# A change to a kernel

A Trainium2 kernel in raw Bass. Each change is traced through the code before it is run; then its result is given, and at the end why.

## The inputs

The reference program's inputs, by name, type and shape:

~~~text
x: float32 [8, 1024, 512]
ctx_512: float32 [8, 64, 256]
g_xattn: float32 [1]
g_ffn: float32 [1]
L0_xattn_Wq: float32 [512, 512]
L0_xattn_bq: float32 [512]
L0_xattn_Wk: float32 [256, 512]
L0_xattn_bk: float32 [512]
L0_xattn_Wv: float32 [256, 512]
L0_xattn_bv: float32 [512]
L0_xattn_Wo: float32 [512, 512]
L0_xattn_bo: float32 [512]
L0_ffn_ternary_weight: int32 [512, 512]
L0_ffn_bias: float32 [512]
L0_ffn_act_scale: float32 []
~~~

## The kernel

This version passes the check below. Parts that the changes do not touch are left out, as marked.

~~~python
from contextlib import ExitStack
import concourse.bass as bass
from concourse import mybir
P = 128
D = 512
HEADS = 16
DK = D // HEADS
B, L, KEYS, DI = 8, 1024, 64, 256
GT = 512
T = GT // P
G = B * L // GT
GPB = L // GT
C = D // P
HPC = P // DK
PAIRS = HEADS // 2
CI = DI // P
VW = 2 * DK + 2
WSCALE = 16.0
PSCALE_LN = 6 * 0.6931471805599453
# ... lines 20 to 25 left out
HALF = P // 2
F32 = mybir.dt.float32
F16 = mybir.dt.float16
# ... lines 29 to 36 left out
LAST_PARTS = ((0, 2), (2, 3), (3, 4))
def has(g):
    return not isinstance(g, int) or 0 <= g < G
def build(nc, x, ctx_in, g_x, g_f, wq, bq, wk, bk, wv, bv, wo, bo, wt, bias, act_scale, out):
    x_g = x.rearrange("b (g p t) d -> (b g) p t d", g=GPB, p=P)
    out_g = out.rearrange("b (g p t) d -> (b g) p t d", g=GPB, p=P)
    with ExitStack() as ctx:
        def sb(name, shape, dt):
            return ctx.enter_context(nc.sbuf_tensor(name, shape, dt))
        def sem(name):
            return ctx.enter_context(nc.semaphore(name))
        ps_score = ctx.enter_context(nc.psum_tensor("ps_score", [P, 2, 1024], F32))
        ps_proj = ctx.enter_context(nc.psum_tensor("ps_proj", [P, 2, 512], F32))
        ps_tr = ctx.enter_context(nc.psum_tensor("ps_tr", [P, 2, 512], F32))
        x_in = sb("x_in", [P, 2, T, D], F32)
        res = sb("res", [P, 2, T, D], F32)
        xn = sb("xn", [P, 2, D], F32)
        xn_hilo = sb("xn_hilo", [P, T, 2, D], F16)
        xnT = sb("xnT", [P, 2, T, 2, C, P], F16)
# ... lines 56 to 63 left out
        att = sb("att", [P, T, D], F32)
        att_hilo = sb("att_hilo", [P, T - 1, 2, D], F16)
# ... lines 66 to 72 left out
        rstd1 = sb("rstd1", [P, 2, T], F32)
        nb1 = sb("nb1", [P, 2, T], F32)
# ... lines 75 to 83 left out
        wo_hi = sb("wo_hi", [P, C, D], F16)
        wo_lo = sb("wo_lo", [P, C, D], F16)
        wt_T = sb("wt_T", [P, C, D], BF16)
# ... lines 87 to 90 left out
        selector = sb("selector", [P, C, 2, KEYS], F16)
        own_half = sb("own_half", [P, 2], F32)
        v2_hi = sb("v2_hi", [P, B // 2, D], F16)
        v2_lo = sb("v2_lo", [P, B // 2, D], F16)
        vb_hi2 = sb("vb_hi", [P, 2, PAIRS, VW], F16)
        vb_lo2 = sb("vb_lo", [P, 2, PAIRS, VW], F16)
        vb_hi, vb_lo = ([block_[:, bank, :, :] for bank in range(2)] for block_ in (vb_hi2, vb_lo2))
        ident = sb("ident", [P, P], F32)
        identb = sb("identb", [P, P], BF16)
# ... lines 100 to 106 stand in the diff
        gate = sb("gate", [P, 2], F32)
        consts = sb("consts", [P, 4], F32)
        wq32 = y[:, :, :]
        wo32 = att[:, :, :]
        wk32 = pT_lo[:, 0:4, :].bitcast(F32).rearrange("p a b -> p (a b)").rearrange("p (k n) -> p k n", k=CI)
# ... lines 112 to 118 stand in the diff
        x_loaded = [sem("x_loaded0"), sem("x_loaded1")]
        res_loaded = [sem("res_loaded0"), sem("res_loaded1")]
        out_stored = [sem("out_stored0"), sem("out_stored1")]
        ctx_loaded, wk_loaded, wv_loaded, wq_loaded, wo_loaded, wt_loaded = (
            sem(n) for n in ("ctx_loaded", "wk_loaded", "wv_loaded", "wq_loaded", "wo_loaded", "wt_loaded"))
        x0_loaded = [sem("x0_loaded0"), sem("x0_loaded1")]
        bqk_loaded, small_loaded = sem("bqk_loaded"), sem("small_loaded")
# ... lines 126 to 132 stand in the diff
        wk_hi_ready, wk_ready, wv_hi_ready, wv_ready = (
            sem(n) for n in ("wk_hi_ready", "wk_ready", "wv_hi_ready", "wv_ready"))
        split_seen = sem("split_seen")
        stats_seen, rounded_seen = sem("stats_seen"), sem("rounded_seen")
        ctx_transposed, ctxT_hi_ready, ctxT_ready = (
            sem(n) for n in ("ctx_transposed", "ctxT_hi_ready", "ctxT_ready"))
        kv_projected, kv_hi_ready, kv_split = (sem(n) for n in ("kv_projected", "kv_hi_ready", "kv_split"))
        wtb_ready, wt_transposed, wt_ready = (sem(n) for n in ("wtb_ready", "wt_transposed", "wt_ready"))
        biases_ready, bias_ready = sem("biases_ready"), sem("bias_ready")
        st1_done, mv1_done, ve1_done, rstd1_done, ln1_done = (
            sem(n) for n in ("st1_done", "mv1_done", "ve1_done", "rstd1_done", "ln1_done"))
        xn_ready, xn_hi_ready, xn_split, xnT_ready = (
            sem(n) for n in ("xn_ready", "xn_hi_ready", "xn_split", "xnT_ready"))
        q_projected, qT_hi_ready, qT_ready = (sem(n) for n in ("q_projected", "qT_hi_ready", "qT_ready"))
# ... lines 147 to 161 left out
        x1_biased, ffn_done, out_ready = sem("x1_biased"), sem("ffn_done"), sem("out_ready")
        yqT_last = sem("yqT_last")
# ... lines 164 to 166 left out
        def y_bank(g, t):
            return score_bank(t) if g == G0 else ps_tr[:, 1 - t % 2, :]
        def ffn_bank(g, t):
            if g == G0:
                return score_bank(t)
            if g == G1:
                return y_bank(g, t) if t >= 2 else ps_proj[:, t % 2, :]
            return ps_proj[:, t % 2, :] if t > 0 else ps_tr[:, 1, :]
        def att_rows(s, t):
# ... lines 176 to 181 stand in the diff
            for s in range(1, LAST_STEP + 1):
                step(s, s // 2, s % 2, s // 2 % 2)
# ... lines 184 to 189 stand in the diff
                         .rearrange("(r p) n -> p r n", p=P)).then_inc(ctx_loaded, 16)
            sp.dma_start(wk32, wk.rearrange("(k p) n -> p k n", p=P)).then_inc(wk_loaded, 16)
            sp.dma_start(bqk_c[:, 0, :], bq).then_inc(bqk_loaded, 16)
            sp.dma_start(bqk_c[:, 1, :], bk).then_inc(bqk_loaded, 16)
# ... lines 194 to 201 stand in the diff
                             (bias_b[:, :], bias.rearrange("(a b) -> a b", a=1).partition_broadcast(P))):
                sp.dma_start(dst, src).then_inc(small_loaded, 16)
            for slot in range(2):
                sp.sem_inc(out_stored[slot], 16)
            def transpose_xn(g, slot, halves=(0, 1)):
                for n in halves:
                    sp.wait_ge(xn_split, T * g + 2 * n + 2)
                    sp.sem_inc(split_seen, 1)
                    tiles = slice(2 * n, 2 * n + 2)
                    sp.dma_start(xnT[:, slot, tiles, :, :, :].rearrange("p t h c n -> p (t h c) n"),
                                 xn_hilo[:, tiles, :, :].rearrange("p t h d -> p (t h d)"),
                                 transpose=True).then_inc(xnT_ready, 16)
            def transpose_yq(g, n):
                sp.wait_ge(yq_ready, 2 * g + n + 1)
                sp.sem_inc(split_seen, 1)
                tiles = slice(2 * n, 2 * n + 2)
                sp.dma_start(yqT[:, tiles, :, :].rearrange("p t c n -> p (t c) n"),
                             yq[:, tiles, :].rearrange("p t d -> p (t d)"), transpose=True).then_inc(yqT_ready[n], 16)
            def place_values(b, bank):
                rows = slice(b % 2 * KEYS, (b % 2 + 1) * KEYS)
                for dst, src in ((vb_hi[bank], v2_hi), (vb_lo[bank], v2_lo)):
                    for h in range(2):
# ... lines 224 to 231 stand in the diff
                                 transpose=True).then_inc(attT_landed[t - 1], 16)
            def step(s, b, slot, bank):
                if has(s - 1) and has(s + 3):
                    sp.wait_ge(xn_ready, T * (s + 2))
                    sp.dma_start(x_in[:, 1 - slot, :, :], x_g[s + 3]).then_inc(x_loaded[1 - slot], 16)
                if has(s):
                    sp.wait_ge(out_stored[slot], 16 * (b + 1))
                    sp.dma_start(res[:, slot, :, :], x_g[s]).then_inc(res_loaded[slot], 16)
                if slot == 0 and has(s - 1):
                    sp.wait_ge(pv_done, T * (s - 1))
                    place_values(b, bank)
                if has(s + 2):
                    transpose_xn(s + 2, slot)
                if has(s - 1):
                    for n in range(2):
                        transpose_yq(s - 1, n)
                transpose_att(s)
# ... lines 249 to 256 stand in the diff
            transpose_xn(1, 1)
            sp.wait_ge(xn_ready, 2 * T)
            sp.dma_start(x_in[:, 1, :, :], x_g[3]).then_inc(x_loaded[1], 16)
# ... lines 260 to 266 stand in the diff
            sp.dma_start(res[:, 1, :, :], x_g[G1]).then_inc(res_loaded[1], 16)
            transpose_yq(G0, 0)
# ... lines 269 to 276 left out
            sp.dma_start(out_g[G0], res[:, 0, :, :]).then_inc(out_stored[0], 16)
            for n, (first, last) in enumerate(LAST_PARTS):
                sp.wait_ge(out_ready, T * G1 + last)
                sp.dma_start(out_g[G1][:, first:last, :], res[:, 1, first:last, :]).then_inc(out_stored[1], 16)
# ... lines 281 to 283 left out
        def _(pe):
            def split_mm(dst, pairs, k0, k1):
                for n, (lhsT, rhs) in enumerate(pairs):
                    last = pe.matmul(dst, lhsT, rhs, start=k0 and n == 0, stop=k1 and n == len(pairs) - 1)
                return last
            def project_q(g, s, slot, c, ks=range(C)):
# ... lines 290 to 299 left out
                cs = slice(c * P, (c + 1) * P)
# ... lines 301 to 346 left out
            def apply_v(s, b, bank, t, pairs=range(PAIRS)):
                if t >= 2:
                    pe.wait_ge(att_ready, T * s + t - 1)
                elif pairs[0] == 0:
                    pe.wait_ge(p_hi_ready, C * s + t + 3)
                if t == 0 and pairs[0] == 0:
                    pe.wait_ge(p_ready, (C - 1) * (s + 1))
                    pe.wait_ge(vb_ready, 64 * (b + 1))
                if t == 0 and pairs[-1] == PAIRS - 1:
                    pe.wait_ge(p_hi_ready, C * (s + 1))
                    pe.wait_ge(p_last_ready, s + 1)
                ts = slice(t * P, (t + 1) * P)
                for p in pairs:
                    col = (p // 4) * 512 + (p % 4) * VW
                    dst = ps_score[:, t % 2, col:col + VW]
                    pe.matmul(dst, pT_hi[:, p, ts], vb_hi[bank][:, p, :], start=True, stop=False)
                    pe.matmul(dst, pT_hi[:, p, ts], vb_lo[bank][:, p, :], start=False, stop=False)
                    last = pe.matmul(dst, pT_lo[:, p, ts], vb_hi[bank][:, p, :], start=False, stop=True)
                if pairs[-1] == PAIRS - 1:
                    last.then_inc(pv_done, 1)
            def transpose_att(s, t):
                if t >= 2:
                    pe.wait_ge(attT_ready, attT_count(s, t - 2))
                else:
                    pe.wait_ge(maxT_ready, s + 1)
                    if s == G1:
                        pe.wait_ge(att_split, (T - 1) * G1)
                    elif has(s - 1):
                        pe.wait_ge(y_rounded, T * s)
                pe.wait_ge(att_ready, T * s + t + 1)
                for c in range(C):
                    last = pe.transpose(ps_tr[:, t % 2, c * P:(c + 1) * P], att[:, t, c * P:(c + 1) * P], ident[:, :])
                last.then_inc(att_transposed, 1)
            def project_out(g, s, t, ks=range(C)):
                if t >= 2:
                    pe.wait_ge(x1_ready, T * g + t - 1)
                elif g == G1:
                    pe.wait_ge(x1_ready, T * G0 + t + 3)
# ... lines 385 to 391 stand in the diff
                    pe.wait_ge(attT_landed[t - 1], 16 * (g + 1))
                for k in ks:
                    last = split_mm(ps_proj[:, t % 2, :],
                                    ((attT[:, t, 0, k, :], wo_hi[:, k, :]), (attT[:, t, 0, k, :], wo_lo[:, k, :]),
                                     (attT[:, t, 1, k, :], wo_hi[:, k, :])), k == 0, k == C - 1)
# ... lines 397 to 417 left out
            def step(s, b, slot, bank):
# ... lines 419 to 437 left out
                for t in range(T):
                    if t == 2:
                        transpose_att(s, 0)
                    if t == 0:
                        apply_v(s, b, bank, 0, range(0, PAIRS - 2))
                    feed_forward(s - 1, s, t)
                    apply_v(s, b, bank, t, range(PAIRS - 2 if t == 0 else 0, PAIRS))
            pe.wait_ge(masks_ready, 2)
            pe.wait_ge(ctx_loaded, 16)
            for k in range(CI):
                for r in range(C):
# ... lines 449 to 498 stand in the diff
            project_q(1, 0, 1, 0, second)
            transpose_max(0)
# ... lines 501 to 506 left out
            score(0, 0, 0, 3)
            project_kv(C + 1)
# ... lines 509 to 527 stand in the diff
            project_out(G0, G1, 0, range(0, 2))
            score_for_max(G1, B1, 1, 2)
# ... lines 530 to 555 left out
        def _(act):
            def copy(dst, src, scale=1.0):
                return nc.scalar.activation(dst, src, ACT.Copy, scale=scale)
            def normalise(g, slot, t):
                if t == 0:
                    act.wait_ge(ln1_done, g + 1)
                n = T * g + t - 1
                if not isinstance(n, int) or n > 0:
                    act.wait_ge(xn_split, n)
                nc.scalar.activation(xn[:, t % 2, :], x_in[:, slot, t, :], ACT.Identity, scale=rstd1[:, slot, t:t + 1],
                                     bias=nb1[:, slot, t:t + 1]).then_inc(xn_ready, 1)
            def high_xn(g, t):
                if t == 0 and has(g - 1):
                    act.wait_ge(xnT_ready, 32 * g)
                act.wait_ge(xn_ready, T * g + t + 1)
                copy(xn_hilo[:, t, 0, :], xn[:, t % 2, :]).then_inc(xn_hi_ready, 1)
            def high_qT(g, c):
                act.wait_ge(q_projected, C * g + c + 1)
                nc.scalar.activation(qT_hi[:, g % 2, c, :], ps_proj[:, c % 2, :], ACT.Identity,
                                     bias=bqk16[:, 0, c:c + 1]).then_inc(qT_hi_ready, 1)
# ... lines 576 to 578 left out
            def probabilities(s, c):
# ... lines 580 to 587 left out
                nc.scalar.activation(p32[:, c % 2, :], ps_score[:, c % 2, :], ACT.Exp, scale=SM_SCALE,
                                     bias=PSCALE_LN).then_inc(p32_ready, 1)
# ... lines 590 to 595 left out
            def scaled_norm2(g, slot, t):
# ... lines 597 to 607 left out
                nc.scalar.activation(y_bank(g, t), res[:, slot, t, :], ACT.Identity, scale=a2[:, t:t + 1],
                                     bias=nb2[:, t:t + 1]).then_inc(y_ready, 1)
            def high_attT(s, t):
                act.wait_ge(att_transposed, attT_count(s, t))
                copy(attT[:, t, 0, :, :], ps_tr[:, t % 2, :].rearrange("p (c n) -> p c n", c=C)).then_inc(attT_hi_ready, 1)
            def high_att(s, t):
                if has(s - 1):
                    act.wait_ge(attT_landed[t - 1], 16 * s)
                act.wait_ge(att_ready, T * s + t + 1)
                copy(att_hilo[:, t - 1, 0, :], att_rows(s, t)).then_inc(att_hi_ready, 1)
            def high_attention(s):
                high_attT(s, 0)
                for t in range(1, T):
                    high_att(s, t)
            def step(s, b, slot, bank):
# ... lines 623 to 649 left out
                high_qT(s + 1, 3)
                high_attention(s)
            def high_kv(n):
                act.wait_ge(kv_projected, n + 1)
                if n < C:
                    nc.scalar.activation(kT_hi[:, n, :], kv_bank(n), ACT.Identity,
                                         bias=bqk16[:, 1, n:n + 1]).then_inc(kv_hi_ready, 1)
                else:
# ... lines 658 to 681 stand in the diff
            high_kv(C)
# ... lines 683 to 689 stand in the diff
            act.wait_ge(wtb_ready, 1)
            probabilities(0, 0)
            probabilities(0, 1)
            high_qT(1, 1)
# ... lines 694 to 696 left out
            high_qT(1, 2)
            high_kv(C + 2)
# ... lines 699 to 716 stand in the diff
                probabilities(G1, c)
            for t in range(T):
                deviation2(G0, 0, t)
            for t in range(2):
                high_attT(G1, t)
            scaled_norm2(G0, 0, 0)
            scaled_norm2(G0, 0, 1)
            for t in range(2, T):
                high_attT(G1, t)
# ... lines 726 to 735 left out
        def _(dve):
            V = nc.vector
            links = [0]
            def link(ins):
                links[0] += 1
                ins.then_inc(chain, 1)
                dve.wait_ge(chain, links[0])
            def variance(g):
                dve.wait_ge(st1_done, T * (g + 1))
                dve.sem_inc(stats_seen, 1)
                for t in range(T):
                    V.bn_aggr(mv1[:, t, :], st1[:, t, :]).then_inc(mv1_done, 1)
                dve.wait_ge(mv1_done, T * (g + 1))
                V.tensor_scalar(ve1[:, :], mv1[:, :, 1], EPS, None, ALU.add).then_inc(ve1_done, 1)
            def stats1(b1, slot, t):
                if t == 0:
                    dve.wait_ge(x_loaded[slot], 16 * b1)
                V.bn_stats(st1[:, t, :], x_in[:, slot, t, :]).then_inc(st1_done, 1)
# ... lines 754 to 762 left out
            def low_qT(g, c):
                dve.wait_ge(qT_hi_ready, C * g + c + 1)
                V.scalar_tensor_tensor(out=qT_lo[:, g % 2, c, :], in0=ps_proj[:, c % 2, :],
                                       scalar=bqk16[:, 0, c:c + 1], in1=qT_hi[:, g % 2, c, :], op0=ALU.add, op1=ALU.subtract).then_inc(qT_ready, 1)
# ... lines 767 to 784 left out
            def shift2(g, n):
# ... lines 786 to 789 left out
                tiles = slice(2 * n, 2 * n + 2)
# ... lines 791 to 795 left out
            def add_ffn(g, slot, t):
                dve.wait_ge(x1_biased, T * g + t + 1)
                dve.wait_ge(ffn_done, T * g + t + 1)
                V.scalar_tensor_tensor(out=res[:, slot, t, :], in0=ffn_bank(g, t), scalar=consts[:, 3:4],
                                       in1=res[:, slot, t, :], op0=ALU.mult, op1=ALU.add).then_inc(out_ready, 1)
            def divide(s, t):
                dve.wait_ge(pv_done, T * s + t + 1)
                heads = (ps_score[:, t % 2, :].rearrange("p (n w) -> p n w", n=2)[:, :, 0:4 * VW]
                         .rearrange("p n (h e) -> p n h e", e=DK + 1))
                den = rden[:, t, :].rearrange("p (n h) -> p n h", n=2)
                V.reciprocal(den, heads[:, :, :, DK]).then_inc(rden_ready, 1)
                dve.wait_ge(rden_ready, T * s + t + 1)
                if s != G1:
# ... lines 809 to 815 stand in the diff
                        dve.wait_ge(att_split, (T - 1) * s + 1)
                V.tensor_tensor(att_rows(s, t).rearrange("p (n h d) -> p n h d", n=2, d=DK), heads[:, :, :, 0:DK],
                                den.unsqueeze(3).broadcast_to([P, 2, 8, DK]), ALU.mult).then_inc(att_ready, 1)
            def low_attT(s, t):
                dve.wait_ge(attT_hi_ready, attT_count(s, t))
                V.tensor_tensor(attT[:, t, 1, :, :], ps_tr[:, t % 2, :].rearrange("p (c n) -> p c n", c=C),
                                attT[:, t, 0, :, :], ALU.subtract).then_inc(attT_ready, 1)
            def low_att(s, t):
                dve.wait_ge(att_hi_ready, (T - 1) * s + t)
                V.tensor_tensor(att_hilo[:, t - 1, 1, :], att_rows(s, t), att_hilo[:, t - 1, 0, :],
                                ALU.subtract).then_inc(att_split, 1)
            def step(s, b, slot, bank):
# ... lines 828 to 873 left out
            def low_kv(n):
                dve.wait_ge(kv_hi_ready, n + 1)
                if n < C:
                    V.scalar_tensor_tensor(out=kT_lo[:, n, :], in0=kv_bank(n), scalar=bqk16[:, 1, n:n + 1],
                                           in1=kT_hi[:, n, :], op0=ALU.add, op1=ALU.subtract).then_inc(kv_split, 1)
                else:
                    V.tensor_tensor(v2_lo[:, n - C, :], kv_bank(n), v2_hi[:, n - C, :],
                                    ALU.subtract).then_inc(kv_split, 1)
# ... lines 882 to 885 left out
            def low_weight(dst, src32, src_hi):
                return V.scalar_tensor_tensor(out=dst, in0=src32, scalar=WSCALE, in1=src_hi,
                                              op0=ALU.mult, op1=ALU.subtract)
# ... lines 889 to 891 left out
            variance(0)
            shift1(0, 0)
            dve.wait_ge(wk_loaded, 16)
            V.tensor_scalar(wk_hi, wk32, WSCALE, None, ALU.mult).then_inc(wk_hi_ready, 1)
            dve.wait_ge(ctxT_hi_ready, 1)
            V.tensor_tensor(ctxT_lo, ps_score[:, 0, :].rearrange("p (k n) -> p k n", k=CI), ctxT_hi,
                            ALU.subtract).then_inc(ctxT_ready, 1)
            dve.wait_ge(wk_hi_ready, 1)
# ... lines 900 to 931 stand in the diff
            low_qT(1, 0)
            for t in range(T):
                stats1(2, 0, t)
            variance(2)
            low_qT(1, 1)
            dve.wait_ge(gates_ready, 1)
            link(V.tensor_scalar(consts[:, 0:1], gate[:, 0:1], 1.0 / SSCALE, None, ALU.mult))
# ... lines 939 to 967 stand in the diff
                add_attention(g, slot, t)
                mean2(g, t)
            def variance2_last(n):
                first, last = LAST_PARTS[n]
                dve.wait_ge(sq2_done, T * G1 + last)
                V.tensor_scalar(ve2[:, first:last], sq2[:, first:last], 1.0 / D, EPS,
                                ALU.mult, ALU.add).then_inc(ve2_done, 1)
            def shift2_last(n):
                first, last = LAST_PARTS[n]
                dve.wait_ge(rstd2_done, 2 * G1 + n + 1)
                V.tensor_scalar(a2[:, first:last], rstd2[:, first:last], consts[:, 2:3], None,
                                ALU.mult).then_inc(a2_done, 1)
# ... lines 980 to 1028 left out
        def _(pool):
            gp = nc.gpsimd
            def rsqrt1(g, slot):
                pool.wait_ge(ve1_done, g + 1)
                gp.tensor_tensor(rstd1[:, slot, :], ve1[:, :], half[:, :], ALU.pow).then_inc(rstd1_done, 1)
            def rsqrt2(g, n):
                pool.wait_ge(ve2_done, 2 * g + n + 1)
                tiles = slice(2 * n, 2 * n + 2)
                gp.tensor_tensor(rstd2[:, tiles], ve2[:, tiles], half[:, tiles], ALU.pow).then_inc(rstd2_done, 1)
            def low_xn(g, t):
                pool.wait_ge(xn_hi_ready, T * g + t + 1)
                gp.tensor_tensor(xn_hilo[:, t, 1, :], xn[:, t % 2, :], xn_hilo[:, t, 0, :],
                                 ALU.subtract).then_inc(xn_split, 1)
            def clip_y(g, n):
                pool.wait_ge(y_rounded, T * g + 2 * n + 2)
                pool.sem_inc(rounded_seen, 1)
                tiles = yq[:, 2 * n:2 * n + 2, :].rearrange("p t d -> p (t d)")
# ... lines 1046 to 1051 left out
            def bias_x(s, b, slot, t):
                if t == 0:
                    pool.wait_ge(res_loaded[slot], 16 * (b + 1))
                gp.tensor_tensor(res[:, slot, t, :], res[:, slot, t, :], bo_b[:, :], ALU.add).then_inc(res_biased, 1)
# ... lines 1056 to 1058 left out
            def step(s, b, slot, bank):
                if has(s + 2):
                    low_xn(s + 2, 0)
                    low_xn(s + 2, 1)
                    low_xn(s + 2, 2)
                rsqrt2(s - 1, 0)
                if has(s + 2):
                    low_xn(s + 2, 3)
                rsqrt2(s - 1, 1)
                low_p(s, 0)
                clip_y(s - 1, 0)
                low_p(s, 1)
                low_p(s, 2)
                clip_y(s - 1, 1)
                pool.wait_ge(p_last_ready, s + 1)
                for t in range(T):
                    bias_x1(s - 1, 1 - slot, t)
                if has(s + 3):
                    rsqrt1(s + 3, 1 - slot)
                for t in range(T):
                    bias_x(s, b, slot, t)
            gp.memset(half[:, :], -0.5).then_inc(half_ready, 1)
            gp.memset(ident[:, :], 0.0).then_inc(masks_zeroed, 1)
# ... lines 1082 to 1087 stand in the diff
                                 pattern=[[-1, P]], channel_multiplier=1).then_inc(masks_ready, 1)
            gp.memset(nmax[:, :, :].rearrange("p t n -> p (t n)").bitcast(F32), 0.0).then_inc(zeroed, 1)
            for block_ in (vb_lo2, vb_hi2):
                gp.memset(block_[:, :, :, :].rearrange("p b a n -> p (b a n)").bitcast(F32), 0.0).then_inc(zeroed, 1)
            pool.wait_ge(zeroed, 3)
            gp.memset(vb_hi2[0:KEYS, :, :, DK:DK + 1], 1.0).then_inc(zeroed, 1)
            gp.memset(vb_hi2[KEYS:P, :, :, 2 * DK + 1:VW], 1.0).then_inc(zeroed, 1)
            pool.wait_ge(zeroed, 5)
            for j in range(HPC):
                pool.wait_ge(own_half_ready, j + 1)
                gp.memset(own_half[j * DK:(j + 1) * DK, j % 2:j % 2 + 1], 1.0).then_inc(own_half_ready, 1)
# ... lines 1099 to 1130 stand in the diff
                tiles = slice(*LAST_PARTS[n])
                pool.wait_ge(ve2_done, 2 * G1 + n + 1)
                gp.tensor_tensor(rstd2[:, tiles], ve2[:, tiles], half[:, tiles], ALU.pow).then_inc(rstd2_done, 1)
            def clip_last(n):
                first, last = LAST_PARTS[n]
                pool.wait_ge(y_rounded, T * G1 + last)
                pool.sem_inc(rounded_seen, 1)
                tiles = yq[:, first:last, :].rearrange("p t d -> p (t d)")
                gp.tensor_scalar(tiles, tiles, QB, -QB, ALU.min, ALU.max).then_inc(yq_ready, 1)
# ... lines 1140 to 1164 left out
def kernel(**inputs):
# ... lines 1166 to 1168 left out
    nc = bacc.Bacc("TRN2", target_bir_lowering=False, num_devices=1)
    arrays, args = {}, []
    for name in INPUTS:
# ... lines 1172 to 1178 stand in the diff
    args.append(nc.dram_tensor("out_x", (B, L, D), F32, kind="ExternalOutput").ap())
    build(nc, *args)
    r = run_bass_kernel_spmd(nc, [arrays], core_ids=[0])
    return r.results[0]["out_x"]
~~~

## The check

Each version is built for the chip and then run in the instruction-level simulator with its race detector on. The run must end, and the outputs must be finite and agree with the reference within bounds. A version can fail by a data race, a semaphore race, a deadlock, NaN or inf, wrong values, a read of memory that it has not written, or a refusal by the build. The simulator fills memory that was never written with NaN and refuses most reads of bytes that still belong to an earlier tile.

## Change 1, to the kernel above

~~~diff
--- before.py
+++ after.py
@@ -100,7 +100,6 @@
         half = sb("half", [P, T], F32)
         bqk_c = sb("bqk_c", [P, 2, C], F32)
         bqk16 = sb("bqk16", [P, 2, C], F32)
-        bv_c = sb("bv_c", [P, C], F32)
         bo_b = sb("bo_b", [P, D], F32)
         bias_b = sb("bias_b", [P, D], F32)
         sc_in = sb("sc_in", [P, 3], F32)
@@ -112,7 +111,8 @@
         wv32 = pT_lo[:, 4:8, :].bitcast(F32).rearrange("p a b -> p (a b)").rearrange("p (k n) -> p k n", k=CI)
         wt32 = pT_hi[:, :, :].bitcast(I32).rearrange("p a b -> p (a b)").rearrange("p (k n) -> p k n", k=C)
         ctx32 = p32[:, 0, :].rearrange("p (r n) -> p r n", r=C)
-        bv_hi, bv_lo = (y[:, 0, i:i + 256].bitcast(F16).rearrange("p (k n) -> p k n", k=C) for i in (0, 256))
+        bv32 = att_hilo[:, 0, :, :].rearrange("p h d -> p (h d)").bitcast(F32)
+        bv_rows, bv_ones = att_hilo[0:HALF, 1, 0, :], att_hilo[0:HALF, 1, 1, 0:P]
         ctxT_hi, ctxT_lo, wk_hi, wk_lo = (attT[:, t, :, :, :].rearrange("p h c n -> p h (c n)") for t in range(T))
         wv_hi, wv_lo = yq[:, 0:2, :].bitcast(F16), yq[:, 2:4, :].bitcast(F16)
         wtb = yqT[:, :, :, :].rearrange("p t c n -> p t (c n)")
@@ -126,7 +126,9 @@
         masks_zeroed, masks_ready, half_ready = sem("masks_zeroed"), sem("masks_ready"), sem("half_ready")
         zeroed, gates_ready, chain = sem("zeroed"), sem("gates_ready"), sem("chain")
         own_half_ready, selector_zeroed = sem("own_half_ready"), sem("selector_zeroed")
-        bqk16_ready, bv_ready, bv_projected = sem("bqk16_ready"), sem("bv_ready"), sem("bv_projected")
+        bqk16_ready, bv_loaded, bv_zeroed = sem("bqk16_ready"), sem("bv_loaded"), sem("bv_zeroed")
+        bv_hi_ready, bv_ready, wv_scaled = sem("bv_hi_ready"), sem("bv_ready"), sem("wv_scaled")
+        xn0_transposed = sem("xn0_transposed")
         wq_hi_ready, wq_ready, wo_hi_ready, wo_ready = (
             sem(n) for n in ("wq_hi_ready", "wq_ready", "wo_hi_ready", "wo_ready"))
         wo_scaled = sem("wo_scaled")
@@ -176,6 +178,8 @@
             return att[:, t, :] if t == 0 or s == G1 else ps_tr[:, t % 2, :]
         def attT_count(g, t):
             return min(g, G1) + t + 1
+        def xn0_bank(t):
+            return ps_tr[:, t, :] if t < 2 else ps_proj[:, t - 2, :]
         def kv_bank(n):
             return ps_score[:, 1 - n // 2, n % 2 * 512:(n % 2 + 1) * 512] if n < C else ps_tr[:, (n + 1) % 2, :]
         def run_steps(step):
@@ -184,6 +188,7 @@
         @block.sync
         def _(sp):
             sp.sem_inc(x_loaded[0], 16)
+            sp.sem_inc(xnT_ready, 32)
             for n in range(2):
                 sp.dma_start(x_in[:, 0, 2 * n:2 * n + 2, :], x_g[0][:, 2 * n:2 * n + 2, :]).then_inc(x0_loaded[n], 16)
             sp.dma_start(ctx32, ctx_in.rearrange("b k n -> (b k) n")
@@ -194,8 +199,10 @@
             sp.dma_start(wq32, wq.rearrange("(k p) n -> p k n", p=P)).then_inc(wq_loaded, 16)
             sp.dma_start(x_in[:, 1, :, :], x_g[1]).then_inc(x_loaded[1], 16)
             sp.dma_start(wv32, wv.rearrange("(k p) n -> p k n", p=P)).then_inc(wv_loaded, 16)
-            for dst, src in ((bv_c[:, :], bv),
-                             (sc_in[:, 0:1], g_x.rearrange("(a b) -> a b", a=1).partition_broadcast(P)),
+            sp.wait_ge(bv_zeroed, 2)
+            for row in (0, DK):
+                sp.dma_start(bv32[row:row + 1, :], bv.rearrange("(a b) -> a b", a=1)).then_inc(bv_loaded, 16)
+            for dst, src in ((sc_in[:, 0:1], g_x.rearrange("(a b) -> a b", a=1).partition_broadcast(P)),
                              (sc_in[:, 1:2], g_f.rearrange("(a b) -> a b", a=1).partition_broadcast(P)),
                              (sc_in[:, 2:3], act_scale.partition_broadcast(P)),
                              (bo_b[:, :], bo.rearrange("(a b) -> a b", a=1).partition_broadcast(P)),
@@ -224,8 +231,8 @@
                         sp.dma_start(dst[h * KEYS:(h + 1) * KEYS, :, h * (DK + 1):h * (DK + 1) + DK],
                                      src[rows, b // 2, :].rearrange("p (a e d) -> p a e d", e=2, d=DK)[:, :, h, :]
                                      ).then_inc(vb_ready, 16)
-            def transpose_att(s):
-                for t in range(1, T):
+            def transpose_att(s, tiles=range(1, T)):
+                for t in tiles:
                     sp.wait_ge(att_split, (T - 1) * s + t)
                     sp.dma_start(attT[:, t, :, :, :].rearrange("p h c n -> p (h c) n"),
                                  att_hilo[:, t - 1, :, :].rearrange("p h d -> p (h d)"),
@@ -249,8 +256,8 @@
                 if has(s - 1):
                     sp.wait_ge(out_ready, T * s)
                     sp.dma_start(out_g[s - 1], res[:, 1 - slot, :, :]).then_inc(out_stored[1 - slot], 16)
-            transpose_xn(0, 0)
             sp.dma_start(wt32, wt.rearrange("(k p) n -> p k n", p=P)).then_inc(wt_loaded, 16)
+            sp.wait_ge(xn0_transposed, T)
             sp.dma_start(wo32, wo.rearrange("(k p) n -> p k n", p=P)).then_inc(wo_loaded, 16)
             sp.wait_ge(xn_ready, T)
             sp.dma_start(x_in[:, 0, :, :], x_g[2]).then_inc(x_loaded[0], 16)
@@ -260,7 +267,12 @@
             sp.wait_ge(zeroed, 5)
             sp.wait_ge(kv_split, C + 1)
             place_values(0, 0)
-            step(0, 0, 0, 0)
+            sp.wait_ge(out_stored[0], 16)
+            sp.dma_start(res[:, 0, :, :], x_g[0]).then_inc(res_loaded[0], 16)
+            transpose_xn(2, 0, (0,))
+            transpose_att(0, (1, 2))
+            transpose_xn(2, 0, (1,))
+            transpose_att(0, (3,))
             sp.wait_ge(kv_split, C + B // 2)
             run_steps(step)
             sp.wait_ge(out_stored[1], 16 * (B1 + 1))
@@ -385,7 +397,7 @@
                 elif has(g - 1):
                     pe.wait_ge(out_ready, T * (g - 1) + t + 3)
                 else:
-                    pe.wait_ge(qT_ready, C + t + 3)
+                    pe.wait_ge(wt_ready, t + 1)
                 if t == 0 or g == G1:
                     pe.wait_ge(attT_ready, attT_count(g, t))
                 else:
@@ -449,50 +461,67 @@
                     last = pe.transpose(ps_score[:, 0, k * 512 + r * P:k * 512 + (r + 1) * P],
                                         ctx32[:, r, k * P:(k + 1) * P], ident[:, :])
             last.then_inc(ctx_transposed, 1)
-            pe.wait_ge(ctxT_ready, 1)
-            pe.wait_ge(wk_ready, 1)
+            def project_k_high(n):
+                cs = slice(n * P, (n + 1) * P)
+                for k in range(CI):
+                    pe.matmul(kv_bank(n), wk_hi[:, k, cs], ctxT_hi[:, k, :], start=k == 0, stop=False)
+            def project_k_low(n):
+                cs = slice(n * P, (n + 1) * P)
+                for k in range(CI):
+                    pe.matmul(kv_bank(n), wk_hi[:, k, cs], ctxT_lo[:, k, :], start=False, stop=False)
+                    last = pe.matmul(kv_bank(n), wk_lo[:, k, cs], ctxT_hi[:, k, :], start=False, stop=k == CI - 1)
+                last.then_inc(kv_projected, 1)
+            def transpose_xn0(t):
+                pe.wait_ge(xn_ready, t + 1)
+                for c in range(C):
+                    last = pe.transpose(xn0_bank(t)[:, c * P:(c + 1) * P], att[:, t, c * P:(c + 1) * P], ident[:, :])
+                last.then_inc(xn0_transposed, 1)
             def project_kv(n):
                 if n == C:
                     pe.wait_ge(wv_ready, 1)
+                    pe.wait_ge(bv_ready, 1)
                 elif n == C + 1:
                     pe.wait_ge(maxT_ready, 1)
                 elif n > C + 1:
                     pe.wait_ge(kv_split, n - 1)
                 cs = slice(n % C * P, (n % C + 1) * P)
+                pe.matmul(kv_bank(n), bv_ones, bv_rows, start=True, stop=False)
                 for k in range(CI):
-                    pairs = (((wk_hi[:, k, cs], ctxT_hi[:, k, :]), (wk_hi[:, k, cs], ctxT_lo[:, k, :]),
-                              (wk_lo[:, k, cs], ctxT_hi[:, k, :])) if n < C else
-                             ((ctxT_hi[:, k, cs], wv_hi[:, k, :]), (ctxT_hi[:, k, cs], wv_lo[:, k, :]),
-                              (ctxT_lo[:, k, cs], wv_hi[:, k, :])))
-                    last = split_mm(kv_bank(n), pairs, k == 0, k == CI - 1)
+                    pairs = ((ctxT_hi[:, k, cs], wv_hi[:, k, :]), (ctxT_hi[:, k, cs], wv_lo[:, k, :]),
+                             (ctxT_lo[:, k, cs], wv_hi[:, k, :]))
+                    last = split_mm(kv_bank(n), pairs, False, k == CI - 1)
                 last.then_inc(kv_projected, 1)
             def transpose_wt(n):
-                bank = ps_tr[:, n, :].bitcast(BF16)
+                bank = ps_proj[:, n, :].bitcast(BF16)
                 for k in (n, n + 2):
                     for o in range(C):
                         last = pe.transpose(bank[:, (k // 2) * D + o * P:(k // 2) * D + (o + 1) * P],
                                             wtb[:, o, k * P:(k + 1) * P], identb[:, :])
                 last.then_inc(wt_transposed, 1)
-            def project_bv():
-                pe.wait_ge(bv_ready, 1)
-                pe.wait_ge(wo_ready, C)
-                for k in range(C):
-                    last = split_mm(ps_tr[:, 1, :], ((bv_hi[:, k, :], wo_hi[:, k, :]), (bv_hi[:, k, :], wo_lo[:, k, :]),
-                                                     (bv_lo[:, k, :], wo_hi[:, k, :])), k == 0, k == C - 1)
-                last.then_inc(bv_projected, 1)
+            pe.wait_ge(ctxT_hi_ready, 1)
+            pe.wait_ge(wk_hi_ready, 1)
+            project_k_high(0)
+            for t in range(T):
+                transpose_xn0(t)
+            project_k_high(1)
+            pe.wait_ge(ctxT_ready, 1)
+            project_k_high(2)
+            project_k_high(3)
+            pe.wait_ge(wk_ready, 1)
             for n in range(C):
-                project_kv(n)
+                project_k_low(n)
+            pe.wait_ge(xn_split, T)
             for k in range(C):
                 pe.wait_ge(wq_ready, k + 1)
                 project_q(0, -1, 0, 0, range(k, k + 1))
             for c in range(1, C):
                 project_q(0, -1, 0, c)
             first, second = range(0, C // 2), range(C // 2, C)
+            project_kv(C)
             pe.wait_ge(kd_hi_ready, 2)
             pe.wait_ge(kv_split, C)
             score_for_max(0, 0, 0, 0)
             score_for_max(0, 0, 0, 1)
-            project_kv(C)
             score_for_max(0, 0, 0, 2)
             project_q(1, 0, 1, 0, first)
             score_for_max(0, 0, 0, 3)
@@ -509,19 +538,19 @@
             project_q(1, 0, 1, 2)
             project_kv(C + 2)
             project_kv(C + 3)
-            pe.wait_ge(kv_split, C + 3)
-            project_bv()
+            apply_v(0, 0, 0, 0)
+            apply_v(0, 0, 0, 1)
             project_q(1, 0, 1, 3)
-            pe.wait_ge(kv_split, C + 4)
+            pe.wait_ge(qT_ready, C + 3)
             pe.wait_ge(wtb_ready, 1)
             transpose_wt(0)
-            pe.wait_ge(biases_ready, 1)
+            pe.wait_ge(kv_split, C + 4)
+            transpose_att(0, 0)
+            apply_v(0, 0, 0, 2)
+            pe.wait_ge(qT_ready, C + 4)
             transpose_wt(1)
-            for t in range(T):
-                apply_v(0, 0, 0, t)
-                if t == 1:
-                    pe.wait_ge(wt_ready, 1)
-                    transpose_att(0, 0)
+            apply_v(0, 0, 0, 3)
+            pe.wait_ge(wo_ready, C)
             run_steps(step)
             score_for_max(G1, B1, 1, 0)
             score_for_max(G1, B1, 1, 1)
@@ -658,24 +687,25 @@
                     copy(v2_hi[:, n - C, :], kv_bank(n)).then_inc(kv_hi_ready, 1)
             act.wait_ge(ctx_transposed, 1)
             copy(ctxT_hi, ps_score[:, 0, :].rearrange("p (k n) -> p k n", k=CI)).then_inc(ctxT_hi_ready, 1)
-            for n in range(2):
-                for t in (2 * n, 2 * n + 1):
-                    normalise(0, 0, t)
-                    high_xn(0, t)
+            act.wait_ge(ln1_done, 1)
+            for t in range(T):
+                nc.scalar.activation(att[:, t, :], x_in[:, 0, t, :], ACT.Identity, scale=rstd1[:, 0, t:t + 1],
+                                     bias=nb1[:, 0, t:t + 1]).then_inc(xn_ready, 1)
+            for t in range(T):
+                act.wait_ge(xn0_transposed, t + 1)
+                copy(xnT[:, 0, t, 0, :, :], xn0_bank(t).rearrange("p (c n) -> p c n", c=C)).then_inc(xn_hi_ready, 1)
             act.wait_ge(wq_loaded, 16)
             for k in range(C):
                 copy(wq_hi[:, k, :], wq32[:, k, :], WSCALE).then_inc(wq_hi_ready, 1)
             act.wait_ge(bqk16_ready, 1)
             for n in range(C):
                 high_kv(n)
-            act.wait_ge(wv_loaded, 16)
-            copy(wv_hi, wv32, WSCALE).then_inc(wv_hi_ready, 1)
+            high_qT(0, 0)
             for t in range(T):
                 normalise(1, 1, t)
                 high_xn(1, t)
-                if t >= 1:
-                    high_qT(0, t - 1)
-            high_qT(0, C - 1)
+                if t < T - 1:
+                    high_qT(0, t + 1)
             act.wait_ge(wo_loaded, 16)
             for k in range(C):
                 copy(wo32[:, k, :], wo32[:, k, :], WSCALE).then_inc(wo_scaled, 1)
@@ -683,7 +713,7 @@
             for k in range(C):
                 act.wait_ge(wo_scaled, k + 1)
                 copy(wo_hi[:, k, :], wo32[:, k, :]).then_inc(wo_hi_ready, 1)
-            act.wait_ge(small_loaded, 16 * 6)
+            act.wait_ge(small_loaded, 16 * 5)
             nc.scalar.activation(gate[:, :], sc_in[:, 0:2], ACT.Tanh).then_inc(gates_ready, 1)
             high_qT(1, 0)
             max_rows(0)
@@ -699,18 +729,23 @@
             high_kv(C + 3)
             normalise(2, 0, 0)
             high_xn(2, 0)
+            high_qT(1, 3)
             normalise(2, 0, 1)
             high_xn(2, 1)
-            high_qT(1, 3)
+            high_attT(0, 0)
+            high_att(0, 1)
+            def high_wt(n):
+                act.wait_ge(wt_transposed, n + 1)
+                copy(wt_T[:, n:C:2, :], ps_proj[:, n, :].bitcast(BF16).rearrange("p (m d) -> p m d", m=2)
+                     ).then_inc(wt_ready, 1)
+            high_wt(0)
+            high_att(0, 2)
+            high_wt(1)
             normalise(2, 0, 2)
             high_xn(2, 2)
+            high_att(0, 3)
             normalise(2, 0, 3)
             high_xn(2, 3)
-            for n in range(2):
-                act.wait_ge(wt_transposed, n + 1)
-                copy(wt_T[:, n:C:2, :], ps_tr[:, n, :].bitcast(BF16).rearrange("p (m d) -> p m d", m=2)
-                     ).then_inc(wt_ready, 1)
-            high_attention(0)
             run_steps(step)
             max_rows(G1)
             for c in range(C):
@@ -809,7 +844,7 @@
                     if t == 1 and has(s - 1):
                         dve.wait_ge(out_ready, T * (s - 1) + 1)
                     elif t == 1:
-                        dve.wait_ge(wt_ready, 2)
+                        dve.wait_ge(kv_split, C + 3)
                     elif t == 2:
                         dve.wait_ge(attT_ready, attT_count(s, 0))
                     elif t == 3:
@@ -900,32 +935,39 @@
             low_weight(wk_lo, wk32, wk_hi).then_inc(wk_ready, 1)
             dve.wait_ge(bqk_loaded, 32)
             V.tensor_scalar(bqk16[:, :, :], bqk_c[:, :, :], WSCALE, None, ALU.mult).then_inc(bqk16_ready, 1)
+            stats1(1, 1, 0)
+            stats1(1, 1, 1)
             for t in range(T):
-                stats1(1, 1, t)
-            variance(1)
+                dve.wait_ge(xn_hi_ready, t + 1)
+                V.tensor_tensor(xnT[:, 0, t, 1, :, :], xn0_bank(t).rearrange("p (c n) -> p c n", c=C),
+                                xnT[:, 0, t, 0, :, :], ALU.subtract).then_inc(xn_split, 1)
             for k in range(C):
                 dve.wait_ge(wq_hi_ready, k + 1)
                 low_weight(wq_lo[:, k, :], wq32[:, k, :], wq_hi[:, k, :]).then_inc(wq_ready, 1)
+            stats1(1, 1, 2)
+            stats1(1, 1, 3)
+            variance(1)
+            low_kv(0)
+            low_kv(1)
             shift1(1, 1)
-            for n in range(C):
-                low_kv(n)
-            dve.wait_ge(wv_hi_ready, 1)
-            low_weight(wv_lo, wv32, wv_hi).then_inc(wv_ready, 1)
+            low_qT(0, 0)
+            dve.wait_ge(bv_loaded, 32)
+            dve.wait_ge(bv_zeroed, 2)
+            for row in (0, DK):
+                V.tensor_scalar(bv_rows[row:row + 1, :], bv32[row:row + 1, :], WSCALE, None, ALU.mult).then_inc(bv_hi_ready, 1)
+            dve.wait_ge(bv_hi_ready, 2)
+            low_weight(bv_rows[DK:DK + 1, :], bv32[DK:DK + 1, :], bv_rows[DK:DK + 1, :]).then_inc(bv_ready, 1)
+            low_kv(2)
+            low_kv(3)
             dve.wait_ge(own_half_ready, 5)
             own_block(kd_hi, kT_hi, kd_hi_ready)
-            low_qT(0, 0)
+            low_qT(0, 1)
+            low_qT(0, 2)
             dve.wait_ge(kv_split, C)
             own_block(kd_lo, kT_lo, kd_lo_ready)
-            low_qT(0, 1)
-            dve.wait_ge(small_loaded, 16 * 6)
-            dve.wait_ge(wq_ready, C)
-            link(V.tensor_copy(bv_hi, bv_c[:, :].unsqueeze(2).broadcast_to([P, C, P])))
-            V.tensor_tensor(bv_lo, bv_c[:, :].unsqueeze(2).broadcast_to([P, C, P]), bv_hi,
-                            ALU.subtract).then_inc(bv_ready, 1)
-            low_qT(0, 2)
-            low_qT(0, 3)
             row_max(0, 0)
             row_max(0, 1)
+            low_qT(0, 3)
             row_max(0, 2)
             row_max(0, 3)
             low_kv(C)
@@ -939,29 +981,27 @@
             link(V.tensor_scalar(consts[:, 1:2], sc_in[:, 2:3], 1e-5, FMAX, ALU.max, ALU.min))
             link(V.reciprocal(consts[:, 2:3], consts[:, 1:2]))
             link(V.tensor_scalar(consts[:, 3:4], gate[:, 1:2], consts[:, 1:2], None, ALU.mult))
-            V.tensor_scalar(bias_b[:, :], bias_b[:, :], gate[:, 1:2], None, ALU.mult).then_inc(bias_ready, 1)
             low_kv(C + 1)
             shift1(2, 0)
             low_p_last(0)
             low_kv(C + 2)
+            low_qT(1, 2)
             low_kv(C + 3)
-            low_qT(1, 2)
-            for t in range(T):
-                stats1(2, 1, t)
-            variance(3)
-            dve.wait_ge(bv_projected, 1)
-            link(V.scalar_tensor_tensor(out=bo_b[:, :], in0=ps_tr[:, 1, :], scalar=1.0 / WSCALE, in1=bo_b[:, :],
-                                        op0=ALU.mult, op1=ALU.add))
-            V.tensor_scalar(bo_b[:, :], bo_b[:, :], gate[:, 0:1], None, ALU.mult).then_inc(biases_ready, 1)
-            low_qT(1, 3)
             divide(0, 0)
             divide(0, 1)
+            V.tensor_scalar(bo_b[:, :], bo_b[:, :], gate[:, 0:1], None, ALU.mult).then_inc(biases_ready, 1)
+            V.tensor_scalar(bias_b[:, :], bias_b[:, :], gate[:, 1:2], None, ALU.mult).then_inc(bias_ready, 1)
+            low_qT(1, 3)
             low_attT(0, 0)
             low_att(0, 1)
             divide(0, 2)
+            stats1(2, 1, 0)
             low_att(0, 2)
             divide(0, 3)
             low_att(0, 3)
+            for t in range(1, T):
+                stats1(2, 1, t)
+            variance(3)
             shift1(3, 1)
             run_steps(step)
             def attention_of(g, slot, t):
@@ -1082,6 +1122,8 @@
             gp.memset(identb[:, :], 0.0).then_inc(masks_zeroed, 1)
             gp.memset(selector[:, :, :, :].rearrange("p c e k -> p (c e k)").bitcast(F32), 0.0).then_inc(selector_zeroed, 1)
             gp.memset(own_half[:, :], 0.0).then_inc(own_half_ready, 1)
+            gp.memset(bv_rows.bitcast(F32), 0.0).then_inc(bv_zeroed, 1)
+            gp.memset(bv_ones, 1.0).then_inc(bv_zeroed, 1)
             pool.wait_ge(masks_zeroed, 2)
             for eye in (ident, identb):
                 gp.affine_select(out=eye[:, :], in_=eye[:, :], compare_op=ALU.not_equal, fill=1.0, base=0,
@@ -1099,32 +1141,44 @@
             pool.wait_ge(own_half_ready, HPC + 1)
             pool.wait_ge(half_ready, 1)
             rsqrt1(0, 0)
-            for t in range(T):
-                low_xn(0, t)
-            rsqrt1(1, 1)
             pool.wait_ge(selector_zeroed, 1)
             for j in range(2):
                 pool.wait_ge(masks_ready, 2 + j)
                 gp.affine_select(out=selector[:, :, :, :], in_=selector[:, :, :, :], compare_op=ALU.not_equal,
                                  fill=SSCALE, base=-j * HALF, pattern=[[-2, C], [-1, 2], [0, KEYS]],
                                  channel_multiplier=1).then_inc(masks_ready, 1)
+            pool.wait_ge(wv_loaded, 16)
+            gp.tensor_scalar(wv32, wv32, WSCALE, None, ALU.mult).then_inc(wv_scaled, 1)
+            pool.wait_ge(wv_scaled, 1)
+            gp.tensor_scalar(wv_hi, wv32, 1.0, None, ALU.mult).then_inc(wv_hi_ready, 1)
+            pool.wait_ge(wv_hi_ready, 1)
+            gp.tensor_tensor(wv_lo, wv32, wv_hi, ALU.subtract).then_inc(wv_ready, 1)
+            rsqrt1(1, 1)
             for t in range(T):
                 low_xn(1, t)
             pool.wait_ge(wt_loaded, 16)
             gp.tensor_scalar(wtb, wt32, -1.0, None, ALU.add).then_inc(wtb_ready, 1)
-            for k in range(C):
+            def low_wo(k):
                 pool.wait_ge(wo_hi_ready, k + 1)
                 gp.tensor_tensor(wo_lo[:, k, :], wo32[:, k, :], wo_hi[:, k, :], ALU.subtract).then_inc(wo_ready, 1)
+            low_wo(0)
+            low_wo(1)
             low_p(0, 0)
             rsqrt1(2, 0)
             low_p(0, 1)
             low_p(0, 2)
-            for t in range(T):
-                low_xn(2, t)
+            low_wo(2)
+            low_wo(3)
+            low_xn(2, 0)
+            low_xn(2, 1)
+            pool.wait_ge(biases_ready, 1)
+            for t in range(2):
+                bias_x(0, 0, 0, t)
+            low_xn(2, 2)
+            bias_x(0, 0, 0, 2)
+            low_xn(2, 3)
             rsqrt1(3, 1)
-            pool.wait_ge(biases_ready, 1)
-            for t in range(T):
-                bias_x(0, 0, 0, t)
+            bias_x(0, 0, 0, 3)
             pool.wait_ge(bias_ready, 1)
             run_steps(step)
             def rsqrt2_last(n):
@@ -1172,7 +1226,7 @@
         a = np.ascontiguousarray(inputs[name])
         if a.ndim == 0:
             a = a.reshape(1, 1)
-        if name in ("L0_xattn_bq", "L0_xattn_bk", "L0_xattn_bv"):
+        if name in ("L0_xattn_bq", "L0_xattn_bk"):
             a = np.ascontiguousarray(a.reshape(C, P).T)
         arrays[f"in_{name}"] = a
         args.append(nc.dram_tensor(f"in_{name}", a.shape, mybir.dt.from_np(a.dtype), kind="ExternalInput").ap())
~~~

### Trace

1. Hunks, in order.
- `bv_c` goes; `bv32` (f32 view of `att_hilo[:,0]`) and `bv_rows`/`bv_ones` (`att_hilo[0:64,1]`) appear.
- New semaphores `bv_loaded`, `bv_zeroed`, `bv_hi_ready`, `wv_scaled`, `xn0_transposed`.
- `xn0_bank` maps tiles 0,1 to `ps_tr` and 2,3 to `ps_proj`.
- SP seeds `xnT_ready` by 32, loads bv rows 0 and 32, drops `transpose_xn(0, 0)`, and opens out `step(0,...)`.
- `project_out` waits `wt_ready`.
- PE splits K projection into high and low, transposes xn0, adds bv in `project_kv`, moves `transpose_wt` to `ps_proj`, and interleaves `apply_v`.
- ACT stages group 0 in `att`; small loads become 5; `high_wt` is interleaved.
- DVE `divide` waits `kv_split`; DVE does xn0 low parts and bv rows, and is reordered.
- Pool takes the wv split, and interleaves `low_wo`, `low_xn` and `bias_x`.
- The host no longer reshapes bv.

2. bv views. `att_hilo[:,0]` is 2*512 f16, hence 512 f32, which fits one bv row. `bv_rows` and `bv_ones` are different halves of tile 1. Pool zeroes `bv_rows` and sets ones, `bv_zeroed` 2. SP waits 2, and DVE waits `bv_loaded` 32 (two DMAs, full total) and `bv_zeroed` 2. DVE writes 16*bv rounded to rows 0 and 32, waits `bv_hi_ready` 2, then row 32 becomes 16*bv minus its rounding. Rows 0 + 32 summed by 64 ones give 16*bv; the other 62 rows are zero. The weight product is also scaled by 16. Only rows loaded by DMA are read from `bv32`. Softmax sums to one, so adding bv to V replaces the former bv@wo addend.

3. Are those bytes overwritten early? `high_att(0, 1)` waits `att_ready` 2, which follows `divide(0, 1)`, later than the bv work on DVE. `high_att(0, 2)` waits for `pv_done` 3 through `att_ready`; PE issues that after `project_kv(C + 3)`, and the Trainium skill's TensorE page says matmuls complete in program order. Both uses are closed.

4. xn0 path. ACT writes `att` tiles 0..3, `xn_ready` 1..4; PE transposes each to its own bank; ACT copies the high half after `xn0_transposed` t+1; DVE subtracts after `xn_hi_ready` t+1. ACT may read bank t+1 while DVE reads bank t: different banks. The layout, column c*128+n on partition p, equals the dropped DMA transpose. SP loads `wo32` (= `att`) only after `xn0_transposed` 4. `project_q(0)` writes `ps_proj` only after `xn_split` 4.

5. `xn_split` now has two incrementers: DVE to 4, then Pool. Can Pool's `low_xn(1, 0)` replace DVE's fourth increment under PE's wait for 4? `normalise(1,1,0)` itself waits on `ln1_done` for 2 and on `xn_split` only for 3. But ACT runs `high_qT(0, 0)` first, which waits `q_projected` 1, after PE's wait for 4. Pool needs `xn_hi_ready` 5 from later ACT work. The race is closed by that placement.
`xnT_ready` is seeded 32 on SP before its own transposes; those wait `xn_split` 6 and 8, landing at 64.

6. K split. Contexts were transposed into `ps_score[:,0]`. `project_k_high(0)` and (1) write `ps_score[:,1]`, free of it; (2) and (3) write half 0 only after `ctxT_ready`, DVE's last read there. Each n has its own 2 KiB bank, so four open groups do not clear one another. The high parts begin with start on k=0; low parts never start.

7. V banks: n=4..7 use `ps_tr` 1,0,1,0. n=4 follows the xn0 wait; n=5 waits `maxT_ready`; n=6 and 7 wait `kv_split` 5 and 6. The bv matmul carries start=True and `split_mm` gets False, so nothing is cleared afterwards. Pool's wv operations touch SBUF only, with waits `wv_scaled` and `wv_hi_ready` between them.

8. `wo32` shares `att`, and PE's `wo_ready` 4 now comes after `apply_v`. Does `divide(0, 0)` overwrite `wo32[:,0]` before Pool reads it? It writes `att[:,0]` only; tiles 1..3 of step 0 go to `ps_tr`. `low_wo(0)` precedes `low_p(0, 0)` on Pool, and `apply_v` waits `p_ready` 3. The GPSIMD page says a core begins the next instruction after its own share, and completion joins all eight, so a later `low_p` completion covers `low_wo(0)`. `low_wo(2)` and (3) read tiles not overwritten here.

9. Wt banks. `transpose_wt(0)` waits `qT_ready` 7, freeing `ps_proj[0]` from q(1,2); `transpose_wt(1)` waits 8. `project_out(0, 0)` and (0,1) wait `wt_ready` 1 and 2. `transpose_att(0, 0)` writes `ps_tr[0]` after `kv_split` 8. `divide(0, 1)` writes `ps_tr[1]` after `kv_split` 7; tiles 2 and 3 wait `attT_ready` and `att_split`.

10. Removed DVE wait on `small_loaded`: DVE reads `sc_in`, `bo_b` and `bias_b` after `gates_ready`, and ACT waits 80 = 16*5 before that increment. Five loads remain. Covered.

11. Deadlock.
- SP passes `bv_zeroed` from early Pool memsets.
- PE's bv wait follows q(0,0..3); q(0,3) needs at most low_qT(0,1), which DVE reaches after bv and `own_block`, neither needing `project_kv(C)`.
- DVE `row_max(0, 0)` now precedes `low_qT(0, 3)`; on `qT_ready`, project_q(1, bank 0) needs only low_qT(0,2), issued before. The body of `score_for_max` is left out; the printed waits before it are on `kd_hi_ready` and `kv_split`, so no cycle is shown.
- Later: PE project_q(1,3) after two `apply_v`; ACT high_qT(1,3); DVE divides 0 and 1, then low_qT(1,3); Pool waits `biases_ready` after `low_xn(2, 1)`. normalise(2,0,2) needs `xn_split` 9, available; normalise(2,0,3) needs 10. SP's first half needs 10, the second 12, reached after ACT `high_att(0, 3)`, which needs `pv_done` 4 and no SP transpose. variance(3) and rsqrt1(3,1) then precede shift1(3,1).

12. Forecast. The riskiest new access is the shared `xn_split` count, closed by `high_qT(0, 0)` before `normalise(1, 1, t)`; next is `divide(0, 0)` over `wo32`, closed by Pool order under `p_ready`. The unseen score helper leaves some doubt. No fault is shown, so a pass is expected.

Verdict before the run: it passes the check (chance of passing: 81 in 100).

### Result

The version passed the check. It also gave the right result on a Trainium2 chip.

## Why change 1 passed

A near version failed with a data race:

~~~text
RaceCondition: Serialization hazard (Pool instruction with Q7 core 2 reading SBUF partitions 32-47 then Pool instruction with Q7 core 0 reading SBUF partitions 32-47): the earlier instruction is Pool instruction #30 and engine Pool is only synchronized with Pool instructions through #28 when the current instruction issues; two Q7 cores both reading, or both writing, the same 16 SBUF partitions at the same time can corrupt data and hang the Pool engine (seen on trn2 hardware). Make the Pool engine wait for the earlier instruction's completion before it issues the current one.
Earlier instruction:
[cut]
~~~

From that version to this one (the hunks that bear on the fault; 3 others are left out):

~~~diff
--- before.py
+++ after.py
@@ -951,4 +952,10 @@
             shift1(1, 1)
             low_qT(0, 0)
+            dve.wait_ge(bv_loaded, 32)
+            dve.wait_ge(bv_zeroed, 2)
+            for row in (0, DK):
+                V.tensor_scalar(bv_rows[row:row + 1, :], bv32[row:row + 1, :], WSCALE, None, ALU.mult).then_inc(bv_hi_ready, 1)
+            dve.wait_ge(bv_hi_ready, 2)
+            low_weight(bv_rows[DK:DK + 1, :], bv32[DK:DK + 1, :], bv_rows[DK:DK + 1, :]).then_inc(bv_ready, 1)
             low_kv(2)
             low_kv(3)
@@ -1148,12 +1155,4 @@
             gp.tensor_tensor(wv_lo, wv32, wv_hi, ALU.subtract).then_inc(wv_ready, 1)
             rsqrt1(1, 1)
-            pool.wait_ge(bv_loaded, 32)
-            gp.tensor_scalar(bv32[DK:DK + 1, :], bv32[DK:DK + 1, :], WSCALE, None, ALU.mult).then_inc(bv_scaled, 1)
-            gp.tensor_scalar(bv_rows[0:1, :], bv32[0:1, :], WSCALE, None, ALU.mult).then_inc(bv_ready, 1)
-            pool.wait_ge(bv_scaled, 1)
-            gp.tensor_scalar(bv_rows[DK:DK + 1, :], bv32[DK:DK + 1, :], 1.0, None, ALU.mult).then_inc(bv_scaled, 1)
-            pool.wait_ge(bv_scaled, 2)
-            gp.tensor_tensor(bv_rows[DK:DK + 1, :], bv32[DK:DK + 1, :], bv_rows[DK:DK + 1, :],
-                             ALU.subtract).then_inc(bv_ready, 1)
             for t in range(T):
                 low_xn(1, t)
~~~

The easiest place to break was the bv row preparation, which works on single rows at partitions 0 and 32.

In the near version Pool did it. Directly after `rsqrt1(1, 1)` it waited only on `pool.wait_ge(bv_loaded, 32)`, a DMA semaphore, then read `bv32[DK:DK + 1, :]`. A Pool instruction's Q7 cores are counted from the operand's start partition. A full-height operand gives partitions 32-47 to core 2; one starting at `DK` = 32 gives them to core 0.

The message names exactly that: core 2 reading 32-47, then core 0 reading 32-47. Pool was synchronised only through #28, and the earlier instruction was #30. The pair is cut off; likely `rsqrt1(1, 1)` reading `ve1` and `half`, then the `bv32` scaling. The rule comes from the message, and the GPSIMD page agrees that consecutive Pool instructions are no barrier between cores.

In this version `V.tensor_scalar(bv_rows[row:row + 1, :], ...)` and the `low_weight` for row `DK` run on DVE, so Pool goes from `rsqrt1(1, 1)` to full-height `low_xn(1, t)`. DVE orders its own work with `dve.wait_ge(bv_loaded, 32)`, `dve.wait_ge(bv_zeroed, 2)` and `dve.wait_ge(bv_hi_ready, 2)`. Pool's remaining offset memsets, on `own_half` and `vb_hi2`, sit behind waits on `own_half_ready` and `zeroed`.

The trace in hindsight. The forecast rested mainly on steps 2 to 8, which follow the bv bytes, the `xn_split` count and `wo32`. Step 2 gives the DVE waits that order the bv rows, and step 8 states that Q7 cores are not held together. However, no step asks which core serves partition 32 for a Pool operand starting there, so the hazard that the near version shows was passed over.

Steps 8 and 11 rested on left-out bodies: `low_p` with its `p_ready` increment, the waits inside `project_q`, and `score_for_max`. The simulator pass settles the deadlock doubts of step 11 for that run; the separate chip run gave the right result.

To carry over. When single-row work at a nonzero start partition is placed on Pool, check which Q7 core serves those partitions in the neighbouring Pool instructions, and whether a wait on Pool's own completion stands between them; in the near version the wait on a DMA, `bv_loaded`, did not order the reported pair.
